# A change to a kernel

A Trainium2 kernel in raw Bass. Each change is traced through the code before it is run; then its result is given, and at the end why.

## The inputs

The reference program's inputs, by name, type and shape:

~~~text
x: float32 [2, 512, 128]
ctx_768: float32 [2, 32, 96]
L0_attn_W_attn: float32 [128, 384]
L0_attn_b_attn: float32 [384]
L0_attn_W_proj: float32 [128, 128]
L0_attn_b_proj: float32 [128]
L0_xattn_Wq: float32 [128, 1024]
L0_xattn_Wk: float32 [96, 1024]
L0_xattn_Wv: float32 [96, 1024]
L0_xattn_Wo: float32 [1024, 128]
L0_xattn_bo: float32 [128]
L0_ffn_router_w: float32 [8, 128]
L0_ffn_gate_w: float32 [8, 352, 128]
L0_ffn_up_w: float32 [8, 352, 128]
L0_ffn_down_w: float32 [8, 128, 352]
~~~

## The kernel

This version passes the check below. Parts that the changes do not touch are left out, as marked.

~~~python
from contextlib import ExitStack
import concourse.bass as bass
from concourse import mybir
F32 = mybir.dt.float32
BF16 = mybir.dt.bfloat16
I32 = mybir.dt.int32
ALU = mybir.AluOpType
ACT = mybir.ActivationFunctionType
AX = mybir.AxisListType
P = 128
B, T, D = 2, 512, 128
QT = T // P
NT = B * QT
H, DH = 16, 8
GH = 4
# ... lines 16 to 22 stand in the diff
XC = XH * XD // P
XS = XH * CT
# ... lines 25 to 35 stand in the diff
    for qt in reversed(range(QT)):
        heads = {3: 1, 2: 1, 1: 2, 0: 2}[qt]
        units += [(qt, j, heads) for j in range(0, GH, heads)]
    return units
def decoder_layer(nc, x, ctx_t, w_attn, b_attn_qk, b_attn_v, w_proj, b_proj, wq_t, wk, wv, wo, bo,
                  router_t, gate_up, down, consts, out):
    units = max_units()
    assert len(units) == UNITS
    with ExitStack() as ctx:
        def sb(name, shape, dt=F32):
# ... lines 46 to 54 stand in the diff
        tile_edges = cst[:, o0:o0 + E * NT].rearrange("p (e k) -> p e k", e=E)
# ... lines 56 to 65 stand in the diff
        b_v_sb = sb("b_v_sb", [P, D])
        w_proj_sb = sb("w_proj_sb", [P, D])
        b_proj_sb = sb("b_proj_sb", [P, D])
# ... lines 69 to 71 left out
        x_sb = sb("x_sb", [P, NT, D])
        xb = sb("xb", [P, NT, D])
        xn = sb("xn", [P, NT, D])
        xn_t = sb("xn_t", [P, B, T])
        stat = sb("stat", [P, 3, NT, 6])
        mv = sb("mv", [P, 3, NT, 2])
        var_eps = sb("var_eps", [P, 3, NT])
        rstd = sb("rstd", [P, 3, NT])
        part = sb("part", [P, 2, 3, B, T], BF16)
        qs = sb("qs", [P, B * H, T], BF16)
        ks = sb("ks", [P, B * H, T], BF16)
        gate_up_sb = qs[:].rearrange("p h t -> p (h t)").bitcast(F32)[:, 0:E * 2 * I]
# ... lines 84 to 93 stand in the diff
        rest = room[:, 2 * B * T:4 * B * T].rearrange("p (w b t) -> p w b t", w=2, b=B)
        o0, n = 4 * B * T, XH * XD
        wk_sb = room[0:CW, o0:o0 + n]
# ... lines 97 to 105 stand in the diff
        k_blk = sb("k_blk", [P, XC, B, 2, CT])
        v_blk = sb("v_blk", [P, XC, B, 2, CT])
        a_sb = sb("a_sb", [P, B, XS])
        bm_sb = sb("bm_sb", [P, B, 4, D])
        tr_sb = sb("tr_sb", [P, 4, P])
        x1 = sb("x1", [P, NT, D])
        x1b = sb("x1b", [P, NT, D])
        xn2 = sb("xn2", [P, 2, D])
        xm = sb("xm", [P, 2, XH])
        xe = sb("xe", [P, 2, XS])
# ... lines 116 to 123 stand in the diff
        chosen = sb("chosen", [P, NT, E])
        chosen_bf = sb("chosen_bf", [P, NT, E], BF16)
        over = sb("over", [P, E, NT])
        expert_tiles = sb("expert_tiles", [P, E])
        zeros_e = sb("zeros_e", [P, E])
        tiles_end = sb("tiles_end", [P, E])
        run_start = sb("run_start", [P, E])
        slot_e = sb("slot_e", [P, NT, E])
        slot_f = sb("slot_f", [P, NT])
        slot = sb("slot", [P, NT], I32)
# ... lines 134 to 147 stand in the diff
            kt_mm kt_read vt_mm vt_read kv_blk_zero a_mm a_read bm_mm bm_read
            unit_ready unit_read mparts_ready m_tr m_t_ready m_rows_even m_rows_odd
            st_ready exp_done masked v_copied pv_done o_copied o_tr attn_ready
            attn_tr attn_t_ready x1_mm x1_ready x1b_ready ln2_stats rstd2 xn2_ready xn2_tr xn2_t_ready
# ... lines 152 to 159 stand in the diff
            return ps[:, n, :]
        S_BANK = (0, 1)
        ST_BANK = (2, 4)
        O_BANK = 6
        MISC = 7
        @block.sync
        def _(sp):
            sp.dma_start(x_sb[:, 0:QT, :], x[0].rearrange("(t p) d -> p t d", p=P)).then_inc(s["x0_in"], 16)
            sp.dma_start(cst[:], consts).then_inc(s["const_in"], 16)
            sp.dma_start(w_attn_sb[:], w_attn).then_inc(s["w_attn_in"], 16)
            sp.dma_start(x_sb[:, QT:NT, :], x[1].rearrange("(t p) d -> p t d", p=P)).then_inc(s["x1_in"], 16)
            sp.dma_start(ctx_sb[:], ctx_t).then_inc(s["ctx_in"], 16)
            sp.dma_start(wk_sb, wk).then_inc(s["wkv_in"], 16)
            sp.dma_start(wv_sb, wv).then_inc(s["wkv_in"], 16)
            sp.dma_start(wq_sb, wq_t.rearrange("(c p) d -> p c d", p=P)).then_inc(s["wqo_in"], 16)
# ... lines 175 to 197 stand in the diff
            sp.dma_start(gate_up_sb, gate_up).then_inc(s["experts_in"], 16)
            sp.dma_start(down_sb, down).then_inc(s["experts_in"], 16)
            sp.wait_ge(s["scattered"], 16 * NT)
            for n in range(3):
                k = NS // 3
# ... lines 203 to 215 stand in the diff
                return nc.scalar.activation(dst, src, ACT.Copy)
            act.dma_start(b_qk_sb[:], b_attn_qk).then_inc(s["bias_in"], 16)
            act.dma_start(b_v_sb[:], b_attn_v.partition_broadcast(P)).then_inc(s["bias_in"], 16)
            act.dma_start(w_proj_sb[:], w_proj).then_inc(s["proj_in"], 16)
            act.dma_start(b_proj_sb[:], b_proj.partition_broadcast(P)).then_inc(s["xbias_in"], 16)
# ... lines 221 to 236 stand in the diff
                    nc.scalar.activation(full[:, w, b, :], bank(2 + w), ACT.Identity,
                                         bias=b_qk_sb[:, w:w + 1]).then_inc(s["full_ready"], 1)
                    nc.scalar.activation(part[:, w, 0, b, :], bank(2 + w), ACT.Identity,
                                         bias=b_qk_sb[:, w:w + 1]).then_inc(s["hi_ready"], 1)
# ... lines 241 to 246 stand in the diff
                for half in range(2):
                    rows = slice(64 * half, 64 * half + 64)
# ... lines 249 to 254 stand in the diff
                     ps[:, 6 + n, :].rearrange("p (c b j) -> p b c j", c=4, b=B)).then_inc(s["a_read"], 1)
            act.wait_ge(s["bm_mm"], 1)
            copy(bm_sb[:].rearrange("p b c d -> p (b c d)"),
                 ps[:, 4:6, :].rearrange("p a n -> p (a n)")).then_inc(s["bm_read"], 1)
            def o_copy(i):
                act.wait_ge(s["pv_done"], QT * (i + 1))
                if i >= 1:
                    act.wait_ge(s["o_tr"], i)
                copy(o_sb[:, :], bank(O_BANK)).then_inc(s["o_copied"], 1)
# ... lines 264 to 271 stand in the diff
                    act.wait_ge(s["st_ready"], u + 1)
                    if i >= 1:
                        act.wait_ge(s["pv_done"], QT * (i - 1) + kt + 1)
                    bk = ST_BANK[pair]
                    nc.scalar.activation(probs[:, kt, 2 * pair:2 * pair + 2, kt * P:T],
                                         ps[:, bk:bk + 2, kt * P:T], ACT.Exp,
                                         scale=float(DH) ** -0.5).then_inc(s["exp_done"], 1)
# ... lines 279 to 289 left out
            def st_a(t):
                act.wait_ge(s["attn_tr"], t + 1)
                copy(tr_sb[:, 0, :], bank(0)[:, 0:P]).then_inc(s["attn_t_ready"], 1)
            def st_c(t):
                act.wait_ge(s["xn2_tr"], t + 1)
                copy(tr_sb[:, 1, :], bank(1)[:, 0:P]).then_inc(s["xn2_t_ready"], 1)
            def st_d(t):
# ... lines 297 to 299 left out
            def st_e(t):
                act.wait_ge(s["xp_tr"], t + 1)
                if t >= 2:
                    act.wait_ge(s["x2_mm"], t - 1)
# ... lines 304 to 312 stand in the diff
                act.wait_ge(s["routed_tr"], n + 1)
                if n >= 2:
                    act.wait_ge(s["up_mm"], n - 1)
                copy(routed_t[:, n % 2, :], bank(0)[:, 0:P]).then_inc(s["routed_t_ready"], 1)
            def mx_b(n):
                act.wait_ge(s["gate_mm"], n + 1)
                if n >= 2:
                    act.wait_ge(s["hidden_ready"], n - 1)
                nc.scalar.activation(act_gate[:, n % 2, :], bank(1 + n % 2)[:, 0:I], ACT.Silu)\
                    .then_inc(s["silu_done"], 1)
            def mx_c(n):
                act.wait_ge(s["hidden_tr"], n + 1)
                if n >= 2:
                    act.wait_ge(s["y_mm"], n - 1)
                copy(hidden_t[:, n % 2, 0:2, :], bank(5)[:, 0:2 * P].rearrange("p (c q) -> p c q", c=2))
                copy(hidden_t[0:IR, n % 2, 2, :], bank(5)[0:IR, 2 * P:3 * P]).then_inc(s["hidden_t_ready"], 1)
            for step in range(NS + 2):
                for fn, lag in ((mx_a, 0), (mx_b, 1), (mx_c, 2)):
                    if 0 <= step - lag < NS:
                        fn(step - lag)
        @block.gpsimd
# ... lines 334 to 340 stand in the diff
                chain[0] += 1
                ins.then_inc(s["pool_chain"], 1)
                pool.wait_ge(s["pool_chain"], chain[0])
            def inv_std(ln, lo, hi, name):
# ... lines 345 to 347 left out
            for b in range(B):
                pool.wait_ge(s["ln1_stats"], QT * (b + 1))
# ... lines 350 to 354 left out
            pool.wait_ge(s["x0_in"], 16)
            pool.wait_ge(s["x1_in"], 16)
# ... lines 357 to 373 left out
            def st_b(t):
                pool.wait_ge(s["ln2_stats"], t + 1)
                inv_std(1, t, t + 1, "rstd2")
                nc.gpsimd.tensor_tensor(x1b[:, t, :], x1[:, t, :], bo_sb[:], ALU.add).then_inc(s["x1b_ready"], 1)
            def st_d(t):
# ... lines 379 to 381 left out
                nc.gpsimd.tensor_tensor(xp[:, t % 2, :].rearrange("p (h j) -> p h j", h=XH),
                                        xe[:, t % 2, :].rearrange("p (h j) -> p h j", h=XH),
                                        xs_sum[:, t % 2, :].unsqueeze(2).to_broadcast([P, XH, CT]), ALU.mult)\
                    .then_inc(s["xp_ready"], 1)
            def st_e(t):
# ... lines 387 to 406 stand in the diff
            def link(ins):
                chain[0] += 1
                ins.then_inc(s["dve_chain"], 1)
                dve.wait_ge(s["dve_chain"], chain[0])
            v = nc.vector
            def stats(ln, t, src, name):
                link(v.bn_stats(stat[:, ln, t, :], src))
                v.bn_aggr(mv[:, ln, t, :], stat[:, ln, t, :]).then_inc(s[name], 1)
            def normalise(dst, src, ln, t):
                return v.tensor_scalar(dst, src, mv[:, ln, t, 0:1], rstd[:, ln, t:t + 1], ALU.subtract, ALU.mult)
# ... lines 417 to 428 stand in the diff
                    normalise(xn[:, t, :], x_sb[:, t, :], 0, t).then_inc(s["xn_ready"], 1)
            for b in range(B):
                for w in range(2):
                    n = 2 * b + w
                    dve.wait_ge(s["full_ready"], n + 1)
                    dve.wait_ge(s["hi_ready"], n + 1)
                    v.tensor_tensor(rest[:, w, b, :], full[:, w, b, :], part[:, w, 0, b, :], ALU.subtract)\
                        .then_inc(s["rest_ready"], 1)
                for w in range(2):
                    n = 2 * b + w
                    dve.wait_ge(s["mid_ready"], n + 1)
                    dve.wait_ge(s["rest_ready"], n + 1)
                    v.tensor_tensor(part[:, w, 2, b, :], rest[:, w, b, :], part[:, w, 1, b, :], ALU.subtract)\
                        .then_inc(s["low_ready"], 1)
# ... lines 443 to 469 stand in the diff
                link(v.reciprocal(den[:], o[:, :, :, DH]))
                b, g = i // GPB, i % GPB
                v.tensor_tensor(attn[:, b * QT:(b + 1) * QT, GH * g:GH * (g + 1), :], o[:, :, :, 0:DH],
                                den[:].unsqueeze(3).to_broadcast([P, QT, GH, DH]), ALU.mult)\
# ... lines 474 to 485 left out
            def st_b(t):
# ... lines 487 to 492 left out
            def st_c(t):
# ... lines 494 to 498 left out
            def st_d(t):
# ... lines 500 to 507 left out
            def st_d2(t):
# ... lines 509 to 512 left out
            def st_e(t):
                dve.wait_ge(s["x2_mm"], t + 1)
                dve.wait_ge(s["x1b_ready"], t + 1)
                v.tensor_tensor(x2[:, t, :], bank(3)[:, 0:P], x1b[:, t, :], ALU.add).then_inc(s["x2_ready"], 1)
                dve.wait_ge(s["x2_ready"], t + 1)
                stats(2, t, x2[:, t, :], "ln3_stats")
            def st_e2(t):
                dve.wait_ge(s["rstd3"], t + 1)
# ... lines 521 to 527 stand in the diff
            lg = bank(5)[:, 0:NT * E].rearrange("p (t e) -> p t e", t=NT)
            def over_e(ap):
                return ap.unsqueeze(2).to_broadcast([P, NT, E])
# ... lines 531 to 550 left out
            v.tensor_copy(slot[:], slot_f[:]).then_inc(s["slot_ready"], 1)
# ... lines 552 to 558 left out
            def mx_b(n):
                dve.wait_ge(s["silu_done"], n + 1)
                dve.wait_ge(s["up_mm"], n + 1)
                if n >= 2:
                    dve.wait_ge(s["hidden_tr"], n - 1)
                v.tensor_tensor(hidden[:, n % 2, :], bank(3 + n % 2)[:, 0:I], act_gate[:, n % 2, :], ALU.mult)\
# ... lines 565 to 613 stand in the diff
                if c % 4 == 3:
                    last.then_inc(s["a_mm"], 1)
            pe.wait_ge(s["vt_read"], 2)
            for b in range(B):
                for c in range(XC):
                    rows = slice(64 * (c % 2), 64 * (c % 2) + 64)
                    last = mm(ps[rows, 4 + b, (c // 2) * D:(c // 2 + 1) * D],
                              v_blk[:, c, b].rearrange("p h j -> p (h j)"), wo_sb[:, c, :])
            last.then_inc(s["bm_mm"], 1)
            def scores(i, lo, hi):
                for u in range(lo, hi):
                    qt, j0, heads = units[u]
                    w = (qt + 1) * P
                    n = UNITS * i + u
                    if n >= 2:
                        pe.wait_ge(s["unit_read"], n - 1)
                    for j in range(heads):
                        hh = GH * i + j0 + j
                        o = bank(S_BANK[u % 2])[:, j * w:(j + 1) * w]
                        mm(o, qs[0:SC, hh, qt * P:(qt + 1) * P], ks[0:SC, hh, 0:w], stop=False)
                        last = mm(o[:, qt * P:w], ident_bf, causal_bf, start=False)
                    last.then_inc(s["unit_ready"], 1)
            def max_transposes(i):
                pe.wait_ge(s["mparts_ready"], i + 1)
# ... lines 638 to 658 stand in the diff
                if kt == 0 and i >= 1:
                    pe.wait_ge(s["o_copied"], i)
                for j in range(GH):
                    last = mm(ps[VW * j:VW * (j + 1), O_BANK, kt * P:T], vg[:, kt, j, :], probs[:, kt, j, kt * P:T],
                              start=(kt == 0), stop=(kt == QT - 1))
                last.then_inc(s["pv_done"], 1)
            def o_transposes(i):
                pe.wait_ge(s["o_copied"], i + 1)
                pe.wait_ge(s["m_t_ready"], min(i + 3, NG))
                if i >= 1:
                    pe.wait_ge(s["attn_ready"], i)
                for qt in range(QT):
                    last = nc.tensor.transpose(bank(MISC)[:, qt * P:(qt + 1) * P], o_sb[:, qt * P:(qt + 1) * P], ident)
# ... lines 672 to 731 stand in the diff
                mm(bank(6 + t % 2), tr_sb[:, 1, :], a_sb[:, t // QT, :]).then_inc(s["xs_mm"], 1)
            def st_e(t):
                pe.wait_ge(s["xp_ready"], t + 1)
                if t >= 1:
                    pe.wait_ge(s["xp_t_ready"], t)
# ... lines 737 to 742 stand in the diff
                for c in range(4):
                    last = mm(bank(3)[:, 0:D], xp_t[:, t % 2, c * P:(c + 1) * P], bm_sb[:, t // QT, c, :],
                              start=(c == 0), stop=(c == 3))
# ... lines 746 to 761 stand in the diff
            pe.wait_ge(s["xsub_ready"], NT)
            for t in range(NT):
                last = mm(bank(6)[:, 0:E], ones_bf[:], chosen_bf[:, t, :], start=(t == 0), stop=(t == NT - 1))
            mm(bank(7)[:, 0:NT * E], before_bf, chosen_bf[:].rearrange("p t e -> p (t e)"), stop=False)
            for back in range(1, NT):
                last = mm(bank(7)[:, back * E:NT * E], ones_bf[:],
                          chosen_bf[:, 0:NT - back].rearrange("p t e -> p (t e)"), start=False, stop=(back == NT - 1))
            last.then_inc(s["counts_mm"], 1)
            pe.wait_ge(s["experts_in"], 32)
            pe.wait_ge(s["experts_known"], 1)
            def mx_a(n):
# ... lines 773 to 779 stand in the diff
                if n >= 2:
                    pe.wait_ge(s["silu_done"], n - 1)
                mm(bank(1 + n % 2)[:, 0:I], routed_t[:, n % 2, :], gate_up_sb[:, bass.ds(off, I)])\
                    .then_inc(s["gate_mm"], 1)
                if n >= 2:
                    pe.wait_ge(s["hidden_ready"], n - 1)
                mm(bank(3 + n % 2)[:, 0:I], routed_t[:, n % 2, :], gate_up_sb[:, bass.ds(off + I, I)])\
                    .then_inc(s["up_mm"], 1)
            def mx_c(n):
                pe.wait_ge(s["hidden_ready"], n + 1)
                if n >= 1:
                    pe.wait_ge(s["hidden_t_ready"], n)
# ... lines 792 to 809 left out
def kernel(**inputs):
# ... lines 811 to 815 left out
    consts = _np.zeros((P, CONST_W), _np.float32)
    r = _np.arange(P)
    consts[:, 0:P] = r[:, None] == r[None, :]
    consts[:, P:2 * P] = _np.where(r[None, :] <= r[:, None], 0.0, -1e30)
    consts[:, 2 * P:3 * P] = r[:, None] < r[None, :]
    o0 = 3 * P
# ... lines 822 to 828 stand in the diff
    arrays = {
        "x": a["x"],
        "ctx_t": a["ctx_768"].transpose(2, 0, 1).reshape(CW, B * CT),
# ... lines 832 to 857 left out
~~~

## The check

Each version is built for the chip and then run in the instruction-level simulator with its race detector on. The run must end, and the outputs must be finite and agree with the reference within bounds. A version can fail by a data race, a semaphore race, a deadlock, NaN or inf, wrong values, a read of memory that it has not written, or a refusal by the build. The simulator fills memory that was never written with NaN and refuses most reads of bytes that still belong to an earlier tile. The race detector takes semaphore waits and drains, with what follows from them, as order. Queue order serves between TensorE's matmuls and transposes, except in the row-tile case below; on another engine it does not order a compute instruction's write after an earlier compute instruction's read, whatever the distance. It also counts as data races, when nothing orders them, two engines on one PSUM bank and 32-partition quadrant, reads included; two matmuls from different row tiles of one tiling mode into one bank and quadrant; and two Pool instructions in which different Q7 cores both read or both write the same 16 partitions, the cores being counted from each operand's start partition. A wait on an engine's compute instruction covers its earlier compute instructions. Most reads of SBUF or PSUM bytes last written under another tensor's name are refused, padding included.

## Change 1, to the kernel above

~~~diff
--- before.py
+++ after.py
@@ -16,7 +16,8 @@
 NG = B * H // GH
 GPB = H // GH
 SC = 9 * DH
-SA = SC + 3
+MP = 2
+SA = SC + MP
 VW = 32
 CT, CW = 32, 96
 XH, XD = 16, 64
@@ -25,11 +26,13 @@
 E, I = 8, 352
 IC = 3
 IR = I - 2 * P
+PW = 2 * D + 1
 NS = (NT * P + E * (P - 1)) // P
+YB = 4
 EPS = 1e-5
 UNITS = 12
 KU = 2 * QT
-CONST_W = 3 * P + E * NT + NS * E + E
+CONST_W = 3 * P + E * NT + NS * E + E + NT
 SPLIT = {"q": 0, "k": 1}
 def max_units():
     units = []
@@ -46,9 +49,9 @@
             return ctx.enter_context(nc.sbuf_tensor(name, shape, dt))
         def sem(name):
             return ctx.enter_context(nc.semaphore(name))
-        parts_dram = nc.dram_tensor("parts_dram", (B, 2, 3, P, T), BF16, kind="Internal").ap()
-        routed_dram = nc.dram_tensor("routed_dram", (NS * P, D), F32, kind="Internal").ap()
-        expert_out_dram = nc.dram_tensor("expert_out_dram", (NS * P, D), F32, kind="Internal").ap()
+        q_parts_dram = nc.dram_tensor("q_parts_dram", (B, H, 3, DH, T), BF16, kind="Internal").ap()
+        k_parts_dram = nc.dram_tensor("k_parts_dram", (B, H, 5, DH, T), BF16, kind="Internal").ap()
+        routed_dram = nc.dram_tensor("routed_dram", (NS * P, PW), F32, kind="Internal").ap()
         cst = sb("cst", [P, CONST_W])
         ident = cst[:, 0:P]
         o0 = 3 * P
@@ -56,10 +59,11 @@
         o0 += E * NT
         tile_index = cst[:, o0:o0 + NS * E].rearrange("p (s e) -> p s e", s=NS)
         first_rank = cst[:, o0 + NS * E:o0 + NS * E + E]
+        token_number = cst[:, CONST_W - NT:CONST_W]
         cbf = sb("cbf", [P, 3 * P], BF16)
         ident_bf, causal_bf, before_bf = cbf[:, 0:P], cbf[:, P:2 * P], cbf[:, 2 * P:3 * P]
         ones_bf = sb("ones_bf", [P, P], BF16)
-        ones_row = sb("ones_row", [3, T], BF16)
+        ones_row = sb("ones_row", [MP, T], BF16)
         neg_half = sb("neg_half", [P, NT])
         w_attn_sb = sb("w_attn_sb", [P, 3 * D])
         b_qk_sb = sb("b_qk_sb", [P, 2])
@@ -84,10 +88,9 @@
         down_sb = ks[:].rearrange("p h t -> p (h t)").bitcast(F32)[:, 0:E * IC * D]
         v_sb = sb("v_sb", [P, NT, H, DH])
         vg = sb("vg", [P, QT, GH, VW])
-        mx = sb("mx", [P, QT, GH])
-        mrest = sb("mrest", [P, QT, GH])
-        mparts = sb("mparts", [P, QT, 3, GH], BF16)
-        m_t = sb("m_t", [3 * GH, T], BF16)
+        mx = sb("mx", [P, 2, QT, GH])
+        mparts = sb("mparts", [P, QT, MP, GH], BF16)
+        m_t = sb("m_t", [MP * GH, T], BF16)
         probs = sb("probs", [P, QT, GH, T])
         room = probs[:].rearrange("p a h t -> p (a h t)")
         full = room[:, 0:2 * B * T].rearrange("p (w b t) -> p w b t", w=2, b=B)
@@ -97,9 +100,11 @@
         wv_sb = room[0:CW, o0 + n:o0 + 2 * n]
         wq_sb = room[:, o0 + 2 * n:o0 + 3 * n].rearrange("p (c d) -> p c d", c=XC)
         wo_sb = room[:, o0 + 3 * n:o0 + 4 * n].rearrange("p (c d) -> p c d", c=XC)
-        routed = room[:, 0:NS * D].rearrange("p (n d) -> p n d", n=NS)
-        y_back = room[:, NS * D:(NS + NT) * D].rearrange("p (n d) -> p n d", n=NT)
-        res = room[:, (NS + NT) * D:(NS + 2 * NT) * D].rearrange("p (n d) -> p n d", n=NT)
+        routed = room[:, 0:NS * PW].rearrange("p (n w) -> p n w", n=NS)
+        o0 = NS * PW
+        y_sb = room[:, o0:o0 + YB * D].rearrange("p (n d) -> p n d", n=YB)
+        o0 += YB * D
+        hidden_t = room[:, o0:o0 + 2 * IC * P].rearrange("p (n c q) -> p n c q", n=2, c=IC)
         o_sb = sb("o_sb", [P, T])
         attn = sb("attn", [P, NT, H, DH])
         den = sb("den", [P, QT, GH])
@@ -116,8 +121,9 @@
         xp = sb("xp", [P, 2, XS])
         xs_sum = sb("xs_sum", [P, 2, XH])
         xp_t = sb("xp_t", [P, 2, XS])
-        x2 = sb("x2", [P, NT, D])
-        xn3 = sb("xn3", [P, NT, D])
+        row = sb("row", [P, NT, PW])
+        xn3, x2 = row[:, :, 0:D], row[:, :, D:2 * D]
+        row_token = row[:, :, 2 * D].bitcast(I32)
         logit_max = sb("logit_max", [P, NT])
         first = sb("first", [P, NT, E])
         first_max = sb("first_max", [P, NT])
@@ -134,14 +140,12 @@
         past = sb("past", [P, NS, E])
         tile_expert_f = sb("tile_expert_f", [P, 2, NS])
         tile_expert = sb("tile_expert", [P, 2, NS], I32)
-        zeros_x = sb("zeros_x", [P, D])
+        empty_row = sb("empty_row", [P, PW])
         routed_t = sb("routed_t", [P, 2, P])
         act_gate = sb("act_gate", [P, 2, I])
         hidden = sb("hidden", [P, 2, I])
-        hidden_t = sb("hidden_t", [P, 2, IC, P])
-        y_sb = sb("y_sb", [P, 2, D])
         ps = ctx.enter_context(nc.psum_tensor("ps", [P, 8, T], F32))
-        names = """x0_in x1_in w_attn_in bias_in const_in ctx_in wkv_in wqo_in proj_in xbias_in router_in experts_in
+        names = """x0_in x1_in ln1_sums w_attn_in bias_in const_in ctx_in wkv_in wqo_in proj_in xbias_in router_in experts_in
             const_ready ones_ready dve_chain act_chain pool_chain pe_chain
             ln1_stats rstd1 xn_ready xn_tr xn_t_ready qk_mm qk_read v_mm v_ready
             full_ready hi_ready rest_ready mid_ready low_ready parts_out0 parts_out1 stack0_in stack1_in ones_in
@@ -152,8 +156,8 @@
             xs_mm xs_taken xsub_ready xexp_done xinv_ready xp_ready xp_tr xp_t_ready x2_mm x2_ready
             ln3_stats rstd3 xn3_ready xn3_tr xn3_t_ready logits_mm chosen_ready counts_mm counts_read slot_ready
             experts_known zero_ready zero_out scattered routed_in routed_tr routed_t_ready
-            gate_mm up_mm silu_done hidden_ready hidden_tr hidden_t_ready y_mm y_ready y_out0 y_out1 gathered
-            res_ready out_done vg_ready xb_ready""".split()
+            gate_mm up_mm silu_done hidden_ready hidden_tr hidden_t_ready y_mm y_ready out_done0 out_done1 out_done2 out_done3
+            tokens_ready vg_ready xb_ready""".split()
         s = {n: sem(n) for n in names}
         block = ctx.enter_context(nc.Block())
         def bank(n):
@@ -175,23 +179,24 @@
             sp.dma_start(wo_sb, wo.rearrange("(c p) d -> p c d", p=P)).then_inc(s["wqo_in"], 16)
             for b in range(B):
                 out_sem, in_sem = s[f"parts_out{b}"], s[f"stack{b}_in"]
-                sp.wait_ge(s["hi_ready"], 2 * b + 2)
-                sp.dma_start(parts_dram[b, :, 0].rearrange("s p t -> p s t"), part[:, :, 0, b, :]).then_inc(out_sem, 16)
-                sp.wait_ge(s["mid_ready"], 2 * b + 2)
-                sp.dma_start(parts_dram[b, :, 1].rearrange("s p t -> p s t"), part[:, :, 1, b, :]).then_inc(out_sem, 16)
-                sp.wait_ge(s["low_ready"], 2 * b + 2)
-                sp.dma_start(parts_dram[b, :, 2].rearrange("s p t -> p s t"), part[:, :, 2, b, :]).then_inc(out_sem, 16)
-                sp.wait_ge(out_sem, 48)
-                for j in range(9):
-                    rows = slice(j * DH, (j + 1) * DH)
-                    hs = slice(b * H, (b + 1) * H)
-                    sp.dma_start(qs[rows, hs, :],
-                                 parts_dram[b, 0, j // 3].rearrange("(h d) t -> d h t", d=DH)).then_inc(in_sem, 16)
-                    sp.dma_start(ks[rows, hs, :],
-                                 parts_dram[b, 1, j % 3].rearrange("(h d) t -> d h t", d=DH)).then_inc(in_sem, 16)
+                for p, ready in enumerate(("hi_ready", "mid_ready", "low_ready")):
+                    for w, dst, places in ((0, q_parts_dram, (p,)), (1, k_parts_dram, (p, p + 3)[:2 if p < 2 else 1])):
+                        sp.wait_ge(s[ready], 2 * b + w + 1)
+                        for place in places:
+                            sp.dma_start(dst[b, :, place], part[:, w, p, b, :]).then_inc(out_sem, 16)
+                sp.wait_ge(out_sem, 16 * 8)
+                for h0, h1 in ((0, GH), (GH, H)):
+                    for r in range(3):
+                        rows, hs = slice(r * 3 * DH, (r + 1) * 3 * DH), slice(b * H + h0, b * H + h1)
+                        sp.dma_start(qs[rows, hs, :],
+                                     q_parts_dram[b, h0:h1].rearrange("h c d t -> (c d) h t"))\
+                            .then_inc(in_sem, 16)
+                        sp.dma_start(ks[rows, hs, :],
+                                     k_parts_dram[b, h0:h1, r:r + 3].rearrange("h c d t -> (c d) h t"))\
+                            .then_inc(in_sem, 16)
             for i in range(NG):
                 sp.wait_ge(s["m_t_ready"], i + 1)
-                for c in range(3):
+                for c in range(MP):
                     sp.dma_start(qs[SC + c:SC + c + 1, GH * i:GH * (i + 1), :],
                                  m_t[GH * c:GH * (c + 1), :]).then_inc(s["m_rows_odd" if i % 2 else "m_rows_even"], 16)
             sp.wait_ge(s["st_ready"], KU * NG)
@@ -203,13 +208,6 @@
                 sp.dma_start(routed[:, n * k:(n + 1) * k, :],
                              routed_dram[n * k * P:(n + 1) * k * P].rearrange("(s p) d -> p s d", p=P))\
                     .then_inc(s["routed_in"], 16)
-            for n in range(NS):
-                sp.wait_ge(s["y_ready"], n + 1)
-                sp.dma_start(expert_out_dram[n * P:(n + 1) * P], y_sb[:, n % 2, :]).then_inc(s[f"y_out{n % 2}"], 16)
-            for n in range(NT):
-                sp.wait_ge(s["res_ready"], n + 1)
-                sp.dma_start(out[n // QT, (n % QT) * P:(n % QT + 1) * P, :], res[:, n, :]).then_inc(s["out_done"], 16)
-            sp.wait_ge(s["out_done"], 16 * NT)
         @block.scalar
         def _(act):
             def copy(dst, src):
@@ -221,16 +219,15 @@
             act.dma_start(bo_sb[:], bo.partition_broadcast(P)).then_inc(s["xbias_in"], 16)
             act.dma_start(router_sb[:], router_t).then_inc(s["router_in"], 16)
             act.wait_ge(s["ones_ready"], 1)
-            act.dma_start(ks[SC:SA, :, :], ones_row[:, :].unsqueeze(1).to_broadcast([3, B * H, T]))\
+            act.dma_start(ks[SC:SA, :, :], ones_row[:, :].unsqueeze(1).to_broadcast([MP, B * H, T]))\
                 .then_inc(s["ones_in"], 16)
-            act.wait_ge(s["zero_ready"], 1)
+            act.wait_ge(s["zero_ready"], 2)
             act.dma_start(routed_dram.rearrange("(s p) d -> p s d", p=P),
-                          zeros_x[:, :].unsqueeze(1).to_broadcast([P, NS, D])).then_inc(s["zero_out"], 16)
-            for b in range(B):
+                          empty_row[:, :].unsqueeze(1).to_broadcast([P, NS, PW])).then_inc(s["zero_out"], 16)
+            def qk_parts(b):
                 act.wait_ge(s["xn_tr"], b + 1)
                 copy(xn_t[:, b, :], bank(b)).then_inc(s["xn_t_ready"], 1)
-            act.wait_ge(s["bias_in"], 32)
-            for b in range(B):
+                act.wait_ge(s["bias_in"], 32)
                 for w in range(2):
                     n = 2 * b + w
                     act.wait_ge(s["qk_mm"], n + 1)
@@ -241,6 +238,7 @@
                 for w in range(2):
                     act.wait_ge(s["rest_ready"], 2 * b + w + 1)
                     copy(part[:, w, 1, b, :], rest[:, w, b, :]).then_inc(s["mid_ready"], 1)
+            qk_parts(0)
             act.wait_ge(s["kv_blk_zero"], 2)
             for w, (mm, read, blk) in enumerate((("kt_mm", "kt_read", k_blk), ("vt_mm", "vt_read", v_blk))):
                 act.wait_ge(s[mm], 1)
@@ -249,6 +247,7 @@
                     last = copy(blk[rows, :, :, half, :],
                                 ps[rows, 4 + w, :].rearrange("p (c b j) -> p c b j", c=XC, b=B))
                     last.then_inc(s[read], 1)
+            qk_parts(1)
             for n in range(2):
                 act.wait_ge(s["a_mm"], n + 1)
                 copy(a_sb[:, :, n * 256:(n + 1) * 256].rearrange("p b (c j) -> p b c j", c=4),
@@ -264,8 +263,8 @@
             def m_copy(i):
                 act.wait_ge(s["m_tr"], i + 1)
                 if i >= 1:
-                    act.wait_ge(s["m_rows_even" if i % 2 else "m_rows_odd"], 48 * ((i - 1) // 2 + 1))
-                copy(m_t[:, :], bank(MISC)[0:3 * GH, 0:T // 2].bitcast(BF16)).then_inc(s["m_t_ready"], 1)
+                    act.wait_ge(s["m_rows_even" if i % 2 else "m_rows_odd"], 16 * MP * ((i - 1) // 2 + 1))
+                copy(m_t[:, :], bank(MISC)[0:MP * GH, 0:T // 2].bitcast(BF16)).then_inc(s["m_t_ready"], 1)
             def exps(i, kt):
                 for pair in range(2):
                     u = KU * i + 2 * kt + pair
@@ -304,9 +303,9 @@
                 copy(xp_t[:, t % 2, :], bank(4)).then_inc(s["xp_t_ready"], 1)
             def st_f(t):
                 act.wait_ge(s["xn3_tr"], t + 1)
-                copy(tr_sb[:, 2, :], bank(1)[:, P:2 * P]).then_inc(s["xn3_t_ready"], 1)
-            for step in range(NT + 3):
-                for fn, lag in ((st_a, 0), (st_c, 0), (st_d, 1), (st_e, 2), (st_f, 3)):
+                copy(tr_sb[:, 2, :], bank(0)[:, P:2 * P]).then_inc(s["xn3_t_ready"], 1)
+            for step in range(NT + 4):
+                for fn, lag in ((st_a, 0), (st_e, 3), (st_c, 1), (st_f, 4), (st_d, 2)):
                     if 0 <= step - lag < NT:
                         fn(step - lag)
             def mx_a(n):
@@ -334,7 +333,8 @@
         def _(pool):
             nc.gpsimd.memset(ones_row[:], 1.0).then_inc(s["ones_ready"], 1)
             nc.gpsimd.memset(neg_half[:], -0.5).then_inc(s["pool_chain"], 1)
-            nc.gpsimd.memset(zeros_x[:], 0.0).then_inc(s["zero_ready"], 1)
+            nc.gpsimd.memset(empty_row[:, 0:2 * D], 0.0).then_inc(s["zero_ready"], 1)
+            nc.gpsimd.memset(empty_row[:, 2 * D:PW].bitcast(I32), 2 * NT * P).then_inc(s["zero_ready"], 1)
             pool.wait_ge(s["pool_chain"], 1)
             chain = [1]
             def link(ins):
@@ -387,20 +387,23 @@
                 pool.wait_ge(s["ln3_stats"], t + 1)
                 inv_std(2, t, t + 1, "rstd3")
             for step in range(NT + 3):
-                for fn, lag in ((st_b, 0), (st_d, 1), (st_e, 2)):
+                for fn, lag in ((st_b, 0), (st_d, 2), (st_e, 3)):
                     if 0 <= step - lag < NT:
                         fn(step - lag)
             pool.wait_ge(s["slot_ready"], 1)
             pool.wait_ge(s["zero_out"], 16)
             for t in range(NT):
                 nc.gpsimd.indirect_dma_start(routed_dram, bass.IndirectOffsetOnAxis(ap=slot[:, t:t + 1], axis=0),
-                                             xn3[:, t, :], None).then_inc(s["scattered"], 16)
-            pool.wait_ge(s["y_out0"], 16 * ((NS + 1) // 2))
-            pool.wait_ge(s["y_out1"], 16 * (NS // 2))
-            for t in range(NT):
-                nc.gpsimd.indirect_dma_start(y_back[:, t, :], None, expert_out_dram,
-                                             bass.IndirectOffsetOnAxis(ap=slot[:, t:t + 1], axis=0))\
-                    .then_inc(s["gathered"], 16)
+                                             row[:, t, :], None).then_inc(s["scattered"], 16)
+            for n in range(NS):
+                pool.wait_ge(s["y_ready"], n + 1)
+                nc.gpsimd.indirect_dma_start(
+                    out.rearrange("b t d -> (b t) d"),
+                    bass.IndirectOffsetOnAxis(ap=routed[:, n, 2 * D:PW].bitcast(I32), axis=0),
+                    y_sb[:, n % YB, :], None, bounds_check=NT * P - 1, oob_is_err=False)\
+                    .then_inc(s[f"out_done{n % YB}"], 16)
+            for k in range(YB):
+                pool.wait_ge(s[f"out_done{k}"], 16 * len(range(k, NS, YB)))
         @block.vector
         def _(dve):
             chain = [0]
@@ -417,12 +420,16 @@
             for b in range(B):
                 dve.wait_ge(s[f"x{b}_in"], 16)
                 for t in range(b * QT, (b + 1) * QT):
-                    stats(0, t, x_sb[:, t, :], "ln1_stats")
-            dve.wait_ge(s["const_in"], 16)
-            v.memset(ones_bf[:], 1.0)
-            v.tensor_copy(cbf[:], cst[:, 0:3 * P]).then_inc(s["const_ready"], 1)
-            v.memset(zeros_e[:], 0.0)
-            for b in range(B):
+                    v.bn_stats(stat[:, 0, t, :], x_sb[:, t, :]).then_inc(s["ln1_sums"], 1)
+                for t in range(b * QT, (b + 1) * QT):
+                    dve.wait_ge(s["ln1_sums"], t + 1)
+                    v.bn_aggr(mv[:, 0, t, :], stat[:, 0, t, :]).then_inc(s["ln1_stats"], 1)
+                if b == 0:
+                    v.memset(ones_bf[:], 1.0)
+                    v.memset(zeros_e[:], 0.0)
+                    dve.wait_ge(s["const_in"], 16)
+                    v.tensor_copy(cbf[:], cst[:, 0:3 * P]).then_inc(s["const_ready"], 1)
+                    v.tensor_copy(row_token, token_number)
                 dve.wait_ge(s["rstd1"], b + 1)
                 dve.wait_ge(s["ln1_stats"], QT * (b + 1))
                 for t in range(b * QT, (b + 1) * QT):
@@ -443,27 +450,27 @@
                 dve.wait_ge(s["v_mm"], b + 1)
                 dve.wait_ge(s["bias_in"], 32)
                 v.tensor_tensor(v_sb[:, b * QT:(b + 1) * QT, :, :].rearrange("p t h d -> p t (h d)"),
-                                ps[:, 1, :].rearrange("p (t n) -> p t n", t=QT),
+                                ps[:, 6 + b, :].rearrange("p (t n) -> p t n", t=QT),
                                 b_v_sb[:, :].unsqueeze(1).to_broadcast([P, QT, D]), ALU.add)\
                     .then_inc(s["v_ready"], 1)
             def maxima(i, lo, hi):
+                if lo == 0 and i >= 2:
+                    dve.wait_ge(s["mparts_ready"], i - 1)
                 for u in range(lo, hi):
                     qt, j, heads = units[u]
                     dve.wait_ge(s["unit_ready"], UNITS * i + u + 1)
                     w = (qt + 1) * P
-                    v.tensor_reduce(mx[:, qt, j:j + heads],
+                    v.tensor_reduce(mx[:, i % 2, qt, j:j + heads],
                                     bank(S_BANK[u % 2])[:, 0:heads * w].rearrange("p (h k) -> p h k", h=heads),
                                     AX.X, ALU.max).then_inc(s["unit_read"], 1)
             def max_parts(i):
                 dve.wait_ge(s["unit_read"], UNITS * (i + 1))
                 if i >= 1:
                     dve.wait_ge(s["m_tr"], i)
-                hi, mid, low = (mparts[:, :, c, :] for c in range(3))
-                link(v.tensor_scalar(hi, mx[:], -1.0, None, ALU.mult))
-                link(v.scalar_tensor_tensor(out=mrest[:], in0=mx[:], scalar=-1.0, in1=hi, op0=ALU.mult,
-                                            op1=ALU.subtract))
-                link(v.tensor_copy(mid, mrest[:]))
-                v.tensor_tensor(low, mrest[:], mid, ALU.subtract).then_inc(s["mparts_ready"], 1)
+                hi, low = mparts[:, :, 0, :], mparts[:, :, 1, :]
+                link(v.tensor_scalar(hi, mx[:, i % 2], -1.0, None, ALU.mult))
+                v.scalar_tensor_tensor(out=low, in0=mx[:, i % 2], scalar=-1.0, in1=hi, op0=ALU.mult,
+                                       op1=ALU.subtract).then_inc(s["mparts_ready"], 1)
             def attn_out(i):
                 dve.wait_ge(s["o_tr"], i + 1)
                 o = bank(MISC).rearrange("p (t h w) -> p t h w", t=QT, h=GH)
@@ -521,7 +528,7 @@
                 dve.wait_ge(s["ln3_stats"], t + 1)
                 normalise(xn3[:, t, :], x2[:, t, :], 2, t).then_inc(s["xn3_ready"], 1)
             for step in range(NT + 4):
-                for fn, lag in ((st_b, 0), (st_c, 0), (st_d, 1), (st_d2, 1), (st_e, 2), (st_e2, 2)):
+                for fn, lag in ((st_c, 1), (st_e2, 4), (st_d, 2), (st_b, 0), (st_d2, 2), (st_e, 3)):
                     if 0 <= step - lag < NT:
                         fn(step - lag)
             dve.wait_ge(s["logits_mm"], NT)
@@ -565,49 +572,48 @@
                     .then_inc(s["hidden_ready"], 1)
             def mx_d(n):
                 dve.wait_ge(s["y_mm"], n + 1)
-                if n >= 2:
-                    dve.wait_ge(s[f"y_out{n % 2}"], 16 * (n // 2))
-                v.tensor_copy(y_sb[:, n % 2, :], bank(6 + n % 2)[:, 0:D]).then_inc(s["y_ready"], 1)
+                if n == 0:
+                    dve.wait_ge(s["routed_in"], 16 * 3)
+                if n >= YB:
+                    dve.wait_ge(s[f"out_done{n % YB}"], 16 * (n // YB))
+                v.tensor_tensor(y_sb[:, n % YB, :], bank(6 + n % 2)[:, 0:D], routed[:, n, D:2 * D], ALU.add)\
+                    .then_inc(s["y_ready"], 1)
             for step in range(NS + 3):
                 for fn, lag in ((mx_b, 1), (mx_d, 3)):
                     if 0 <= step - lag < NS:
                         fn(step - lag)
-            dve.wait_ge(s["gathered"], 16 * NT)
-            for t in range(NT):
-                v.tensor_tensor(res[:, t, :], x2[:, t, :], y_back[:, t, :], ALU.add).then_inc(s["res_ready"], 1)
         @block.tensor
         def _(pe):
             def mm(o, lhs, rhs, start=True, stop=True):
                 return nc.tensor.matmul(o, lhs, rhs, start=start, stop=stop)
+            pe.wait_ge(s["const_in"], 16)
+            def qkv(b):
+                for t in range(QT):
+                    n = b * QT + t
+                    pe.wait_ge(s["xn_ready"], n + 1)
+                    last = nc.tensor.transpose(bank(b)[:, t * P:(t + 1) * P], xn[:, n, :], ident)
+                last.then_inc(s["xn_tr"], 1)
+                pe.wait_ge(s["w_attn_in"], 16)
+                pe.wait_ge(s["xn_t_ready"], b + 1)
+                for w in range(2):
+                    if b >= 1:
+                        pe.wait_ge(s["hi_ready"], w + 1)
+                    mm(bank(2 + w), w_attn_sb[:, w * D:(w + 1) * D], xn_t[:, b, :]).then_inc(s["qk_mm"], 1)
+                for t in range(QT):
+                    last = mm(bank(6 + b)[:, t * D:(t + 1) * D], xn_t[:, b, t * P:(t + 1) * P],
+                              w_attn_sb[:, 2 * D:3 * D])
+                last.then_inc(s["v_mm"], 1)
+            qkv(0)
             pe.wait_ge(s["ctx_in"], 16)
             pe.wait_ge(s["wkv_in"], 32)
             for w, (name, wt) in enumerate((("kt_mm", wk_sb), ("vt_mm", wv_sb))):
                 for c in range(XC):
                     last = mm(bank(4 + w)[:, c * B * CT:(c + 1) * B * CT], wt[:, c * P:(c + 1) * P], ctx_sb[:])
                 last.then_inc(s[name], 1)
-            pe.wait_ge(s["const_in"], 16)
-            for b in range(B):
-                for t in range(QT):
-                    n = b * QT + t
-                    pe.wait_ge(s["xn_ready"], n + 1)
-                    last = nc.tensor.transpose(bank(b)[:, t * P:(t + 1) * P], xn[:, n, :], ident)
-                last.then_inc(s["xn_tr"], 1)
-            pe.wait_ge(s["w_attn_in"], 16)
-            for b in range(B):
-                pe.wait_ge(s["xn_t_ready"], b + 1)
-                for w in range(2):
-                    if b >= 1:
-                        pe.wait_ge(s["hi_ready"], w + 1)
-                    mm(bank(2 + w), w_attn_sb[:, w * D:(w + 1) * D], xn_t[:, b, :]).then_inc(s["qk_mm"], 1)
-                if b >= 1:
-                    pe.wait_ge(s["v_ready"], b)
-                else:
-                    pe.wait_ge(s["xn_t_ready"], 2)
-                for t in range(QT):
-                    last = mm(bank(1)[:, t * D:(t + 1) * D], xn_t[:, b, t * P:(t + 1) * P], w_attn_sb[:, 2 * D:3 * D])
-                last.then_inc(s["v_mm"], 1)
+            qkv(1)
             pe.wait_ge(s["wqo_in"], 32)
             pe.wait_ge(s["kt_read"], 2)
+            pe.wait_ge(s["v_ready"], B)
             for c in range(XC):
                 last = mm(bank(6 + c // 4)[:, (c % 4) * P:(c % 4 + 1) * P], wq_sb[:, c, :],
                           k_blk[:, c].rearrange("p b h j -> p (b h j)"))
@@ -638,21 +644,20 @@
                 if i >= 3:
                     pe.wait_ge(s["attn_ready"], i - 2)
                 for qt in range(QT):
-                    last = nc.tensor.transpose(bank(MISC)[0:3 * GH, qt * P // 2:(qt + 1) * P // 2].bitcast(BF16),
+                    last = nc.tensor.transpose(bank(MISC)[0:MP * GH, qt * P // 2:(qt + 1) * P // 2].bitcast(BF16),
                                                mparts[:, qt].rearrange("p c h -> p (c h)"), ident_bf)
                 last.then_inc(s["m_tr"], 1)
-            def scores_t(i, kt):
-                if kt == 0:
-                    pe.wait_ge(s["m_rows_odd" if i % 2 else "m_rows_even"], 48 * (i // 2 + 1))
-                for pair in range(2):
-                    u = KU * i + 2 * kt + pair
-                    if u >= 2:
-                        pe.wait_ge(s["exp_done"], u - 1)
-                    for j in range(2):
-                        hh = GH * i + 2 * pair + j
-                        last = mm(bank(ST_BANK[pair] + j)[:, kt * P:T], ks[0:SA, hh, kt * P:(kt + 1) * P],
-                                  qs[0:SA, hh, kt * P:T])
-                    last.then_inc(s["st_ready"], 1)
+            def scores_t(i, kt, pair):
+                if kt == 0 and pair == 0:
+                    pe.wait_ge(s["m_rows_odd" if i % 2 else "m_rows_even"], 16 * MP * (i // 2 + 1))
+                u = KU * i + 2 * kt + pair
+                if u >= 2:
+                    pe.wait_ge(s["exp_done"], u - 1)
+                for j in range(2):
+                    hh = GH * i + 2 * pair + j
+                    last = mm(bank(ST_BANK[pair] + j)[:, kt * P:T], ks[0:SA, hh, kt * P:(kt + 1) * P],
+                              qs[0:SA, hh, kt * P:T])
+                last.then_inc(s["st_ready"], 1)
             def weighted(i, kt):
                 pe.wait_ge(s["masked"], KU * i + 2 * kt + 2)
                 pe.wait_ge(s["vg_ready"], QT * i + kt + 1)
@@ -672,60 +677,55 @@
                 last.then_inc(s["o_tr"], 1)
             pe.wait_ge(s["const_ready"], 1)
             pe.wait_ge(s["v_ready"], B)
-            pe.wait_ge(s["stack0_in"], 16 * 18)
+            pe.wait_ge(s["stack0_in"], 16 * 6)
             pe.wait_ge(s["a_read"], 2)
             scores(0, 0, UNITS)
             max_transposes(0)
+            pe.wait_ge(s["stack0_in"], 16 * 12)
             scores(1, 0, UNITS)
             pe.wait_ge(s["ones_in"], 16)
             pe.wait_ge(s["bm_read"], 1)
             for i in range(NG + 1):
                 if i + 2 == GPB:
-                    pe.wait_ge(s["stack1_in"], 16 * 18)
-                if i < NG:
-                    scores_t(i, 0)
-                if i >= 1:
-                    weighted(i - 1, QT - 1)
-                if i + 2 < NG:
-                    scores(i + 2, 0, 3)
-                if i + 1 < NG:
-                    max_transposes(i + 1)
-                if i < NG:
-                    scores_t(i, 1)
-                    weighted(i, 0)
-                if i + 2 < NG:
-                    scores(i + 2, 3, 6)
-                if i >= 1:
-                    o_transposes(i - 1)
-                if i < NG:
-                    scores_t(i, 2)
-                    weighted(i, 1)
-                if i + 2 < NG:
-                    scores(i + 2, 6, 9)
-                if i < NG:
-                    scores_t(i, 3)
-                    weighted(i, 2)
-                if i + 2 < NG:
-                    scores(i + 2, 9, UNITS)
+                    pe.wait_ge(s["stack1_in"], 16 * 12)
+                for kt in range(QT):
+                    if i < NG:
+                        scores_t(i, kt, 0)
+                    if i + 2 < NG:
+                        scores(i + 2, 3 * kt, 3 * kt + 1)
+                    if i < NG:
+                        scores_t(i, kt, 1)
+                    if i + 2 < NG:
+                        scores(i + 2, 3 * kt + 1, 3 * kt + 2)
+                    if kt >= 1 and i < NG:
+                        weighted(i, kt - 1)
+                    if kt == 0 and i >= 1:
+                        weighted(i - 1, QT - 1)
+                    if kt == 0 and i + 1 < NG:
+                        max_transposes(i + 1)
+                    if kt == 1 and i >= 1:
+                        o_transposes(i - 1)
+                    if i + 2 < NG:
+                        scores(i + 2, 3 * kt + 2, 3 * kt + 3)
             pe.wait_ge(s["proj_in"], 16)
             def st_a(t):
                 if t == 0:
                     pe.wait_ge(s["attn_ready"], NG)
-                if t >= 1:
-                    pe.wait_ge(s["attn_t_ready"], t)
+                if t >= 5:
+                    pe.wait_ge(s["xn3_t_ready"], t - 4)
                 nc.tensor.transpose(bank(0)[:, 0:P], attn[:, t].rearrange("p h d -> p (h d)"), ident)\
                     .then_inc(s["attn_tr"], 1)
+            def st_a2(t):
                 pe.wait_ge(s["attn_t_ready"], t + 1)
                 if t >= 1:
                     pe.wait_ge(s["x1_ready"], t)
                 mm(bank(2)[:, 0:D], tr_sb[:, 0, :], w_proj_sb[:]).then_inc(s["x1_mm"], 1)
             def st_c(t):
                 pe.wait_ge(s["xn2_ready"], t + 1)
-                if t >= 4:
-                    pe.wait_ge(s["xn3_t_ready"], t - 3)
                 if t >= 1:
                     pe.wait_ge(s["xn2_t_ready"], t)
                 nc.tensor.transpose(bank(1)[:, 0:P], xn2[:, t % 2, :], ident).then_inc(s["xn2_tr"], 1)
+            def st_c2(t):
                 pe.wait_ge(s["xn2_t_ready"], t + 1)
                 if t >= 2:
                     pe.wait_ge(s["xsub_ready"], t - 1)
@@ -737,6 +737,7 @@
                 for c in range(4):
                     last = nc.tensor.transpose(bank(4)[:, c * P:(c + 1) * P], xp[:, t % 2, c * P:(c + 1) * P], ident)
                 last.then_inc(s["xp_tr"], 1)
+            def st_e2(t):
                 pe.wait_ge(s["xp_t_ready"], t + 1)
                 if t >= 1:
                     pe.wait_ge(s["x2_ready"], t)
@@ -746,16 +747,18 @@
                 last.then_inc(s["x2_mm"], 1)
             def st_f(t):
                 pe.wait_ge(s["xn3_ready"], t + 1)
-                pe.wait_ge(s["xn2_t_ready"], min(t + 4, NT))
+                pe.wait_ge(s["attn_t_ready"], min(t + 5, NT))
                 if t >= 1:
                     pe.wait_ge(s["xn3_t_ready"], t)
-                nc.tensor.transpose(bank(1)[:, P:2 * P], xn3[:, t, :], ident).then_inc(s["xn3_tr"], 1)
+                nc.tensor.transpose(bank(0)[:, P:2 * P], xn3[:, t, :], ident).then_inc(s["xn3_tr"], 1)
+            def st_f2(t):
                 pe.wait_ge(s["xn3_t_ready"], t + 1)
                 if t == 0:
                     pe.wait_ge(s["router_in"], 16)
                 mm(bank(5)[:, t * E:(t + 1) * E], tr_sb[:, 2, :], router_sb[:]).then_inc(s["logits_mm"], 1)
-            for step in range(NT + 3):
-                for fn, lag in ((st_a, 0), (st_c, 0), (st_e, 2), (st_f, 3)):
+            for step in range(NT + 4):
+                for fn, lag in ((st_a, 0), (st_e, 3), (st_c, 1), (st_f, 4),
+                                (st_a2, 0), (st_e2, 3), (st_c2, 1), (st_f2, 4)):
                     if 0 <= step - lag < NT:
                         fn(step - lag)
             pe.wait_ge(s["chosen_ready"], 1)
@@ -773,7 +776,7 @@
                 pe.wait_ge(s["routed_in"], 16 * 3)
                 if n >= 1:
                     pe.wait_ge(s["routed_t_ready"], n)
-                nc.tensor.transpose(bank(0)[:, 0:P], routed[:, n, :], ident).then_inc(s["routed_tr"], 1)
+                nc.tensor.transpose(bank(0)[:, 0:P], routed[:, n, 0:D], ident).then_inc(s["routed_tr"], 1)
             def mx_b(n):
                 off = pe.value_load(tile_expert[0:1, 0, n:n + 1], min_val=0, max_val=(E - 1) * 2 * I)
                 pe.wait_ge(s["routed_t_ready"], n + 1)
@@ -822,7 +825,8 @@
     consts[:, o0:o0 + E * NT] = _np.tile(P * _np.arange(NT), E)
     o0 += E * NT
     consts[:, o0:o0 + NS * E] = _np.repeat(_np.arange(NS), E)
-    consts[:, o0 + NS * E:] = E - _np.arange(E)
+    consts[:, o0 + NS * E:o0 + NS * E + E] = E - _np.arange(E)
+    consts[:, CONST_W - NT:] = P * _np.arange(NT)[None, :] + r[:, None]
     down = a["L0_ffn_down_w"].transpose(0, 2, 1)
     down = _np.concatenate([down, _np.zeros((E, IC * P - I, D), down.dtype)], axis=1)
     b_attn = a["L0_attn_b_attn"]
~~~

### Trace

1. The diff, hunk by hunk.
- Constants: `MP = 2`, `SA = SC + MP`, `PW = 257`, `YB = 4`, and NT more columns in `cst`.
- DRAM: `q_parts_dram` and `k_parts_dram` replace `parts_dram`. `routed_dram` rows grow to 257 words. `expert_out_dram` goes.
- SBUF: `mx` gets two slots. `mparts` and `m_t` shrink. `routed`, `y_sb` and `hidden_t` live in `room`. `row` holds `xn3`, `x2` and a token number. `empty_row` replaces `zeros_x`.
- Semaphores: `ln1_sums`, `out_done0..3` and `tokens_ready` are added. The gather and `res` ones go.
- sync: eight part stores per batch, then twelve stack loads in two head groups, all twelve on `stack{b}_in`. The output stores go.
- scalar: `qk_parts(0)`, the context K/V copies, then `qk_parts(1)`. Xn3 moves to bank 0, and the stage lags change.
- gpsimd: two memsets of `empty_row`, wider scatters, and scatters to `out` with a bounds check.
- vector: layer norm 1 per batch, `row_token`, V read from bank `6 + b`, two-part maxima, and the residual added in `mx_d`.
- tensor: `qkv(b)`, finer interleaving, waits of `16 * 6` then `16 * 12` on `stack0_in`, and split stages.
- host: the constant columns.

2. Space in `room`: it has QT*GH*T = 8192 words. NS = (1024 + 1016)//128 = 15, so `routed` takes 15*257 = 3855. `y_sb` ends at 4367 and `hidden_t` at 5135. They fit and do not overlap. All bytes keep the name `probs`. The earlier `probs` reads by TensorE precede `hidden_tr` and `y_mm`, which the new writers wait for.

3. Layer norm 1. For t = 0..3 each `bn_stats` increments `ln1_sums`, and `bn_aggr` waits for t + 1. Batch 1 waits for 5 to 8. Each wait covers its own row on an in-order engine. `row_token` comes after `const_in`, and its reader, the scatter, waits for `slot_ready`, a later DVE increment.

4. Does the new start deadlock? TensorE `qkv(0)` needs four `xn_ready`, then `xn_t_ready` 1 from `qk_parts(0)`. ACT needs `qk_mm` 1 and 2, then `rest_ready` 1 and 2, which DVE gives from `full_ready` and `hi_ready`. TensorE then does both context products before `qkv(1)`. ACT copies them before `qk_parts(1)`. `qkv(1)` waits for `hi_ready` 1 and 2, so banks 2 and 3 have been read. V goes to banks 6 and 7. The `a_mm` products that reuse them follow `pe.wait_ge(s["v_ready"], B)`. There is no cycle and no bank clash here.

5. Are the nine product blocks still all there? `k_parts_dram` places 0..4 receive hi, mid, low, hi, mid. For r = 0, 1, 2 the slice `r:r + 3` gives hi/mid/low, mid/low/hi and low/hi/mid, against q hi/mid/low each time. All nine pairs appear once. Stores: q has 3 and k has 2 + 2 + 1 = 5, so `16 * 8` is the full count of `parts_out`. Source `[128, 512]` against destination `[16, 8, 512]` has equal element order. Unequal shapes also occur in the `m_t` row copy, though how the builder splits partitions for this one is not shown.

6. The stack loads for batch 0. The loop is `for h0, h1 in ((0, GH), (GH, H))`, then three r, then a q and a k load. That is six loads for heads 0..3 and six for heads 4..15, each `.then_inc(in_sem, 16)` with the same `stack0_in`. Between the sixth and the seventh there is no wait on the sync queue. All twelve can be in flight, and the semaphore climbs to 192.

TensorE does `pe.wait_ge(s["stack0_in"], 16 * 6)`, then `scores(0, 0, UNITS)`, which reads `qs[0:SC, hh, ...]` and `ks[0:SC, hh, 0:w]` for hh = 0..3. It needs precisely the first six loads.

Does 96 mean that those six have landed? The Trainium skill's DMA page says that completion is not FIFO per issuing engine. It also says that with two DMAs in flight on one semaphore, the later one's early engine completions can fill the count before the earlier has fully landed. Here 96 can be five whole early loads plus sixteen engine increments of later ones. The wait can be met by different increments, and a block of rows of `qs` or `ks` may be unwritten when read. Nothing printed closes this. TensorE has no other wait on these loads before `scores(0)`; `const_ready`, `v_ready` and `a_read` say nothing of them.

The other shared DMA semaphores waited on in printed lines are either waited for at their full count (`routed_in` 48, `wkv_in` 32, `parts_out` 128) or split by slot, as `m_rows_even` and `m_rows_odd` are. `stack0_in` at `16 * 12` is full, and so is `stack1_in`. Only the `16 * 6` wait is partial.

7. Maxima. `mx[:, i % 2]` is reused at i after `mparts_ready` i - 1, which head group i - 2 gives. Two parts of -max leave a small error that is common to a query's numerator and denominator, so it cancels. The `m_t` waits are `16 * MP * ((i - 1)//2 + 1)`, which counts 32 per group of one parity and matches `range(MP)`.

8. Stages. Bank 0 now holds both the attention and the xn3 transposes. At step 5, `st_a(5)` waits for `xn3_t_ready` 1, from `st_f(0)` at step 4. `st_f(1)` then waits for `attn_t_ready` 6, the copy of `st_a(5)`. `st_a2(t)` waits for `attn_t_ready` t + 1 before the next `st_a`. ACT reads and TensorE writes of bank 0 therefore alternate. At step s TensorE needs `xn2_ready` s, whose chain lies in DVE and Pool step s - 1 and DVE step s, so no cycle shows.

9. Experts. An empty slot holds token 2048, above `bounds_check=NT * P - 1` = 1023, and is dropped with `oob_is_err=False`. Real rows carry `P * t + r`, the flat row of `out`. DVE waits for `routed_in` 48 before its first `y_ready`, so the Pool offsets have landed. `y_sb` slot 0 at n = 4 waits for `out_done0` 16. At the end the counts are 4, 4, 4, 3 scatters, as `len(range(k, NS, YB))` gives. Each slot has its own semaphore, so these counts are unambiguous.

10. The one fault found is the partial wait of step 6. It is structural: whatever the timing, the increments of twelve unordered loads share a count that is tested at 96. The consequence in memory would be a read of `qs` or `ks` beside an unfinished load, but the ambiguous wait itself is met first, at TensorE's wait before `scores(0)`. The forecast is a semaphore race, with a data race on `qs`/`ks` as the alternative form. A pass would need the checker to order loads of one queue, which the skill denies.

Verdict before the run: it fails with a semaphore race (chance of passing: 12 in 100).

### Result

The version failed with a semaphore race.

~~~text
SemaphoreRace: PE (I-1854) waits for semaphore $135 stack0_in >= 96, which can be met by SP (I-76) (incremented it to 16), SP (I-77) (incremented it to 32), SP (I-78) (incremented it to 48), SP (I-79) (incremented it to 64), SP (I-80) (incremented it to 80), SP (I-81) (incremented it to 96) and also by SP (I-82) (incremented it to 112), SP (I-83) (incremented it to 128), SP (I-84) (incremented it to 144), SP (I-85) (incremented it to 160), SP (I-86) (incremented it to 176), SP (I-87) (incremented it to 192): on hardware the wait may pass after either.
~~~

## Trying a fix

Step 6 found this fault: PE's `stack0_in >= 96` is the wait before `scores(0, 0, UNITS)`; I-76 to I-81 are the loads of heads 0 to 3, I-82 to I-87 those of heads 4 to 15. The early group needs its own semaphore; no other printed partial count shows the slip.

~~~diff
--- before.py
+++ after.py
@@ -150,4 +150,5 @@
             ln1_stats rstd1 xn_ready xn_tr xn_t_ready qk_mm qk_read v_mm v_ready
             full_ready hi_ready rest_ready mid_ready low_ready parts_out0 parts_out1 stack0_in stack1_in ones_in
+            stack0_first_in
             kt_mm kt_read vt_mm vt_read kv_blk_zero a_mm a_read bm_mm bm_read
             unit_ready unit_read mparts_ready m_tr m_t_ready m_rows_even m_rows_odd
@@ -187,4 +188,6 @@
                 sp.wait_ge(out_sem, 16 * 8)
                 for h0, h1 in ((0, GH), (GH, H)):
+                    if b == 0:
+                        in_sem = s["stack0_first_in" if h0 == 0 else "stack0_in"]
                     for r in range(3):
                         rows, hs = slice(r * 3 * DH, (r + 1) * 3 * DH), slice(b * H + h0, b * H + h1)
@@ -678,9 +681,9 @@
             pe.wait_ge(s["const_ready"], 1)
             pe.wait_ge(s["v_ready"], B)
-            pe.wait_ge(s["stack0_in"], 16 * 6)
+            pe.wait_ge(s["stack0_first_in"], 16 * 6)
             pe.wait_ge(s["a_read"], 2)
             scores(0, 0, UNITS)
             max_transposes(0)
-            pe.wait_ge(s["stack0_in"], 16 * 12)
+            pe.wait_ge(s["stack0_in"], 16 * 6)
             scores(1, 0, UNITS)
             pe.wait_ge(s["ones_in"], 16)
~~~

Each batch 0 semaphore now counts six loads and is tested at its full 96, so no later load can stand in; batch 1 keeps twelve at 192. Heads 0 to 3 are covered before `scores(0)`, the rest before `scores(1)`. One semaphore is added to about 117 printed names. The remaining risk is a later fault that the early stop hid, in the reordered stages or the scatters to `out`; the printed waits there appear to hold. Chance of passing: 77 in 100.

The patched version passed the check.

The run confirms the cure: `stack0_first_in` and `stack0_in` each count six loads of batch 0, and each wait at `16 * 6` takes all of them; the patched version was not run on a chip. No order is added and no overlap given up, since the two sets can still be in flight together and `scores(0, 0, UNITS)` still starts on the first. `stack1_in` needs no mending, its wait being the full count of twelve. The printed list holds 114 names before the patch, not about 117; with the new one it holds 115.

## Why change 1 failed

The rule that decides the case is that a count stands for particular DMAs only if no increment outside them can help to reach it. An outside increment is safe when it is ordered after the wait, or after the increments that the wait counts. The second six loads were ordered after neither.

Before the change, 18 loads met a wait of `16 * 18`, a full count, which protected these lines.

A chip would be exposed too. The DMA page of the Trainium skill says that two DMAs in flight on one semaphore can let such a wait pass early, with stale data seen on trn2. `scores(0)` could then read rows of `qs` or `ks` not yet loaded; that is not run for this kernel.

The trace in hindsight. The forecast of a semaphore race was right, and by the real cause. Step 6 decided it, and its sum of five whole loads plus sixteen later engine increments does give 96. Step 5 left open how the builder splits partitions for the reshaped part stores; the patched version keeps those stores unchanged, so the build takes them. The data race that step 10 named as an alternative form does not appear in the patched version. The stage orders of step 8 and the output scatters of step 9 also stand unchanged there, and the check passes with them.

To carry over. When a change lets a consumer start after the first part of a batch of DMAs, check whether later DMAs on the same semaphore can be in flight together with the first ones before that wait passes; if they can, a partial count does not say which of them have landed.
